# A change to a kernel

A Trainium2 kernel in raw Bass. Each change is traced through the code before it is run; then its result is given, and at the end why.

## The inputs

From the reference program:

~~~python
kernel_name = 'mk_gnn_preln_d2_gnn_r64_a4eb6a'
~~~

The reference program's inputs, by name, type and shape:

~~~text
x: float32 [100000, 64]
src: int32 [25000]
dst: int32 [25000]
edge_attr_32: float32 [25000, 32]
edge_attr_64: float32 [25000, 64]
edge_weight: float32 [25000]
node_vec: float32 [100000]
L0_gnn_mW1: float32 [160, 128]
L0_gnn_mb1: float32 [128]
L0_gnn_mW2: float32 [128, 64]
L0_gnn_mb2: float32 [64]
L0_gnn_uW1: float32 [128, 128]
L0_gnn_ub1: float32 [128]
L0_gnn_uW2: float32 [128, 64]
L0_gnn_ub2: float32 [64]
L1_gnn_W: float32 [192, 128]
L1_gnn_b: float32 [128]
L1_gnn_g1: float32 [128]
L1_gnn_b1: float32 [128]
L1_gnn_g2: float32 [64]
L1_gnn_b2: float32 [64]
~~~

## The kernel

This version passes the check below. Parts that the changes do not touch are left out, as marked.

~~~python
from contextlib import ExitStack
import concourse.bass as bass
from concourse import mybir
F32 = mybir.dt.float32
I32 = mybir.dt.int32
BF16 = mybir.dt.bfloat16
ALU = mybir.AluOpType
ACT = mybir.ActivationFunctionType
X = mybir.AxisListType.X
P = 128
D = 64
H = 128
N = 100000
E = 25000
J = 16
CHUNK = P * J
CHUNKS = -(-N // CHUNK)
NP = CHUNKS * CHUNK
GT = 4
GROUP = GT * P
GROUPS = -(-E // GROUP)
EP = GROUPS * GROUP
TILES = GROUPS * GT
DUMP = NP
ROWS = NP + GROUP + (EP - E)
EPS = 1e-5
assert GROUPS % 2 == 1 and CHUNKS % 2 == 1
def known(n):
    return isinstance(n, int)
def await_(eng, s, n):
    if not known(n) or n > 0:
        eng.wait_ge(s, n)
def build(nc, x, gat, key_cols, key_src, key_dst, ea32_t, ea64_t, edge_w, edge_w_cols, node_w, weights, out):
    agg = nc.dram_tensor("agg_table", [ROWS, D], F32, kind="Internal").ap()
    ctab = nc.dram_tensor("centred_table", [NP, D], F32, kind="Internal").ap()
    nsum = nc.dram_tensor("nsum_table", [ROWS, D], F32, kind="Internal").ap()
    chunk_rows = lambda t, g: t[bass.ds(g * CHUNK, CHUNK), :].rearrange("(p j) d -> p j d", j=J)
    ctx = ExitStack()
    with ctx:
        def sb(name, shape, dt=F32):
            return ctx.enter_context(nc.sbuf_tensor(name, shape, dt))
        def sem(name):
            return ctx.enter_context(nc.semaphore(name))
        bank = [ctx.enter_context(nc.psum_tensor(f"bank{i}", [P, 512], F32)) for i in range(8)]
        ident = sb("ident", [P, P])
        ones = sb("ones", [P, P])
        before = sb("before", [P, GROUP])
        dump_rows = sb("dump_rows", [P, GT], I32)
# ... lines 49 to 67 left out
        ew = sb("ew", [P, TILES])
        nw = sb("nw", [P, CHUNKS * J])
        wsum = sb("wsum", [P, 2])
        wsum_inv = sb("wsum_inv", [P, 2])
        m1 = sb("m1", [P, CHUNKS * J])
        r1 = sb("r1", [P, CHUNKS * J])
# ... lines 74 to 76 left out
        tmp = sb("tmp", [P, 8])
        A1 = sb("A1", [P, 1])
        B1 = sb("B1", [P, 1])
        A2 = sb("A2", [P, 2, D])
        B2 = sb("B2", [P, 2, D])
        coef = sb("coef", [P, 2])
        row_tmp = sb("row_tmp", [P, 4, D])
        kcols = sb("kcols", [P, 2, TILES], I32)
        kcolf = sb("kcolf", [P, 2, TILES])
        gidx = sb("gidx", [P, 2, 2 * GT], I32)
        krow = sb("krow", [P, 2, GROUP], I32)
        eat = sb("eat", [D, 2, GROUP])
        ewr = sb("ewr", [P, 2, GROUP])
        gx = sb("gx", [P, 2, 2 * GT, D])
        gc = sb("gc", [P, 2 * GT, D])
        gsq = sb("gsq", [P, 2 * GT, D])
        gh = sb("gh", [P, 2 * GT, D])
        gst = sb("gst", [P, 4, 2 * GT])
        ght = sb("ght", [P, GROUP])
        ghid = sb("ghid", [P, GROUP])
        gmsg = sb("gmsg", [P, GT, D])
        gtot = sb("gtot", [P, 2, GT, D])
        same = sb("same", [P, 2, GT, GROUP], BF16)
# ... lines 100 to 105 stand in the diff
        sidx = sb("sidx", [P, 2, GT], I32)
        big = sb("big", [P, EP])
        def area(i, shape=(J, D)):
            n = shape[0] * shape[1]
            return big[:, i * J * D:i * J * D + n].rearrange("p (a b) -> p a b", b=shape[1])
        zeros = area(20)
        bcj = lambda ap: ap.rearrange("p (a o) -> p a o", o=1).to_broadcast([P, ap.shape[1], D])
        bcd = lambda ap: ap.rearrange("p (a d) -> p a d", a=1).to_broadcast([P, J, D])
        chain = [sem("dve_chain"), 0]
        s_const = sem("s_const")
        s_cpool = sem("s_cpool")
        s_zero = sem("s_zero")
        s_wdve = sem("s_wdve")
        s_wpe = sem("s_wpe")
        s_cdve = sem("s_cdve")
        NLOADS = 18
        def setup_sync(sp):
            W = weights
            loads = [
                (w_msg1[:, :], W["mW1"][0:P, :]), (w_msg1e[:, :], W["mW1"][P:P + 32, :]),
                (b_msg1[:, :], W["mb1"].rearrange("(p a) -> p a", a=1)), (w_msg2[:, :], W["mW2"]),
                (b_msg2[:, :], W["mb2"].partition_broadcast(P)), (w_upd1[:, :], W["uW1"]),
                (b_upd1[:, :], W["ub1"].rearrange("(p a) -> p a", a=1)), (w_upd2[:, 0:D], W["uW2"]),
# ... lines 129 to 135 left out
            assert len(loads) == NLOADS
# ... lines 137 to 151 left out
        def setup_vector(dve):
# ... lines 153 to 156 left out
            nc.vector.memset(zeros, 0.0).then_inc(s_zero, 1)
# ... lines 158 to 172 left out
            link(nc.vector.tensor_copy(wsum[:, :], bank[0][:, 0:2]))
# ... lines 174 to 177 left out
        def setup_tensor(pe):
# ... lines 179 to 181 left out
            nc.tensor.matmul(bank[0][:, 0:2], ones[:, :], tmp[:, 1:3], start=True, stop=True).then_inc(s_wpe, 1)
        s_step = sem("s_step")
        s_gi = [sem(f"s_gi{b}") for b in range(2)]
        s_ga = [sem(f"s_ga{b}") for b in range(2)]
        s_gx = [sem(f"s_gx{b}") for b in range(2)]
        s_c = sem("s_c")
        s_sq = sem("s_sq")
        s_ss = sem("s_ss")
        s_std = sem("s_std")
        s_h = sem("s_h")
        s_tp = sem("s_tp")
        s_ht = sem("s_ht")
        s_m1 = sem("s_m1")
        s_hid = sem("s_hid")
        s_m2 = sem("s_m2")
        s_msg = sem("s_msg")
        s_hi = sem("s_hi")
        s_rest = sem("s_rest")
        s_mid = sem("s_mid")
        s_low = sem("s_low")
        s_same = sem("s_same")
        s_sidx = sem("s_sidx")
        s_m3 = sem("s_m3")
        s_tot = sem("s_tot")
        s_sc = sem("s_sc")
# ... lines 207 to 214 stand in the diff
                sp.dma_start(gidx[:, b, :], gat[bass.ds(g, 1), :, :].rearrange("g p c -> (g p) c")).then_inc(s_gi[b], 16)
            def load(b, g):
                await_(sp, s_same, g - 1)
# ... lines 218 to 228 stand in the diff
                             zeros.rearrange("p j d -> p (j d)")[:, 0:n]).then_inc(s, 16)
            def zero_nsum(g):
                sp.dma_start(chunk_rows(nsum, g), zeros).then_inc(s_znsum, 16)
# ... lines 232 to 252 stand in the diff
                indices(u + 1, 0, u * 2 + 2)
                load(1, u * 2 + 1)
                zero_nsum(u * 2 + 1)
            load(0, GROUPS - 1)
            zero_nsum(CHUNKS - 1)
            zero_tail(nsum, s_znsum)
        def edges0_gpsimd(pool):
            def gather(b, ks):
                for k in ks:
                    pool.indirect_dma_start(gx[:, b, k, :], None, x,
                                            bass.IndirectOffsetOnAxis(gidx[:, b, k:k + 1], 0)).then_inc(s_gx[b], 16)
            def gather_start(u, b, g):
                pool.wait_ge(s_gi[b], 16 * (u + 1))
                await_(pool, s_c, g - 1)
# ... lines 267 to 295 stand in the diff
            ch = sem("p1_chain")
            chm = sem("p1_msg_chain")
            PER = 8
            def msg(b, g):
                dve.wait_ge(s_m2, g + 1)
# ... lines 301 to 308 stand in the diff
            def low(g):
                dve.wait_ge(s_mid, g + 1)
                nc.vector.tensor_tensor(gparts[:, 0, 2, :, :], grest[:, :, :], gparts[:, 0, 1, :, :], ALU.subtract).then_inc(s_low, 1)
            def group(u, b, g):
                k = [0]
                def link(ins):
                    k[0] += 1
                    ins.then_inc(ch, 1)
                    dve.wait_ge(ch, g * PER + k[0])
                rows = gx[:, b, :, :]
                bc = lambda i: gst[:, i, :].rearrange("p (a o) -> p a o", o=1).to_broadcast([P, 2 * GT, D])
                dve.wait_ge(s_gx[b], 128 * (u + 1))
                await_(dve, s_h, g)
                link(nc.vector.reduce_sum(gst[:, 0, :], rows, X))
                link(nc.vector.tensor_scalar(gst[:, 1, :], gst[:, 0, :], 1.0 / D, None, ALU.mult))
                nc.vector.tensor_tensor(gc[:, :, :], rows, bc(1), ALU.subtract).then_inc(s_c, 1)
                dve.wait_ge(s_ga[b], 32 * (u + 1))
                await_(dve, s_m3, g - 1)
                for j in range(GT):
                    half = HALF * (j // 2)
                    ins = nc.vector.tensor_scalar(same[:, b, j, 0:HALF], krow[:, b, half:half + HALF],
                                                  kcolf[:, 0, bass.ds(g * GT + j, 1)], None, ALU.is_equal)
                ins.then_inc(s_same, 1)
# ... lines 332 to 340 left out
                link(nc.vector.reciprocal(gst[:, 0, :], gst[:, 3, :]))
                link(nc.vector.scalar_tensor_tensor(out=dumped[:, b, :], in0=cnt[:, 0, :], scalar=1.0,
                                                    in1=dump_f[:, :], op0=ALU.min, op1=ALU.mult))
                await_(dve, s_tp, g)
                nc.vector.scalar_tensor_tensor(out=gh[:, :, :], in0=gc[:, :, :], scalar=0.0, in1=bc(0),
                                               op0=ALU.max, op1=ALU.mult).then_inc(s_h, 1)
                if not known(g) or g > 0:
                    msg(1 - b, g - 1)
                    low(g - 1)
                assert k[0] == PER
            group(0, 0, 0)
            group(0, 1, 1)
            with dve.Fori(1, GROUPS // 2) as u:
                for b in range(2):
                    group(u, b, u * 2 + b)
            group(GROUPS // 2, 0, GROUPS - 1)
            msg(0, GROUPS - 1)
            low(GROUPS - 1)
        def edges0_scalar(act):
            def late(b, g):
                act.wait_ge(s_msg, g + 1)
                await_(act, s_m3, g)
# ... lines 363 to 373 stand in the diff
                act.wait_ge(s_ss, g + 1)
                nc.scalar.activation(gst[:, 3, :], gst[:, 2, :], ACT.Sqrt, bias=eps_col[:, :],
                                     scale=1.0 / D).then_inc(s_std, 1)
                if not known(g) or g > 0:
                    late(1 - b, g - 1)
# ... lines 379 to 395 stand in the diff
                pe.wait_ge(s_same, g + 1)
                await_(pe, s_tot, g)
                for i in range(GT):
                    pair = i // 2 * 2
                    for j in (pair, pair + 1):
                        for part in range(3):
                            ins = nc.tensor.matmul(bank[3][:, D * i:D * i + D],
                                                   same[:, b, j, P * (i - pair):P * (i - pair) + P],
                                                   gparts[:, 0, part, j, :], start=(j == pair and part == 0),
                                                   stop=(j == pair + 1 and part == 2))
                ins.then_inc(s_m3, 1)
            def group(u, b, g):
                pe.wait_ge(s_h, g + 1)
                for j in range(GT):
                    ins = nc.tensor.transpose(bank[0][:, P * j:P * j + P],
                                              gh[:, 2 * j:2 * j + 2, :].rearrange("p a d -> p (a d)"), ident[:, :])
                ins.then_inc(s_tp, 1)
                if not known(g) or g > 0:
                    sums(1 - b, g - 1)
                pe.wait_ge(s_ht, g + 1)
                pe.wait_ge(s_ga[b], 32 * (u + 1))
                nc.tensor.matmul(bank[1][:, :], w_msg1[:, :], ght[:, :], start=True, stop=False)
                nc.tensor.matmul(bank[1][:, :], w_msg1e[:, :], eat[0:32, b, :], start=False, stop=True).then_inc(s_m1, 1)
                pe.wait_ge(s_hid, g + 1)
                for j in range(GT):
                    ins = nc.tensor.matmul(bank[2][:, D * j:D * j + D], ghid[:, P * j:P * j + P], w_msg2[:, :],
                                           start=True, stop=True)
                ins.then_inc(s_m2, 1)
            group(0, 0, 0)
            group(0, 1, 1)
            with pe.Fori(1, GROUPS // 2) as u:
# ... lines 427 to 429 left out
            sums(0, GROUPS - 1)
# ... lines 431 to 455 left out
        ha = [area(10, (J, 2 * D)), area(12, (J, 2 * D))]
        hts = [area(14, (4, P))[:, :, :], area(15, (4, P))]
        hids = [area(16, (4, P)), area(17, (4, P))]
        nst = big[:, 18 * J * D:18 * J * D + 16 * J].rearrange("p (a j) -> p a j", j=J)
        Q = J // 4
        LAST = CHUNKS - 1
        def periods(eng, period):
            period(0, 0, 0)
            period(0, 1, 1)
            with eng.Fori(1, CHUNKS // 2 - 1) as u:
                for b in range(2):
                    period(u, b, u * 2 + b)
            for g in range(CHUNKS - 3, CHUNKS):
                period(g // 2, g % 2, g)
        def has(g):
            return not known(g) or 0 <= g <= LAST
        def nodes0_sync(sp):
            def load_x(u, b, g):
                await_(sp, s_nc, g - 1)
                sp.dma_start(xin[b], chunk_rows(x, g)).then_inc(s_nx[b], 16)
            def load_a(u, b, g):
                await_(sp, s_ntp, 4 * (g - 1))
                sp.dma_start(ha[b][:, :, D:2 * D], chunk_rows(agg, g)).then_inc(s_na[b], 16)
            def period(u, b, g):
# ... lines 480 to 484 left out
                sp.dma_start(chunk_rows(ctab, g), c1[b]).then_inc(s_nst[b], 16)
            load_x(0, 0, 0)
            load_x(0, 1, 1)
            sp.wait_ge(s_sc, 64 * GROUPS)
# ... lines 489 to 511 left out
        def nodes0_vector(dve):
            cha = sem("p2_chain_sum")
            chb = sem("p2_chain_h")
            def mean(u, b, g):
# ... lines 516 to 520 left out
                nc.vector.tensor_scalar(m1[:, bass.ds(g * J, J)], nst[:, 0, :], 1.0 / D, None, ALU.mult)
# ... lines 522 to 532 left out
            def update(u, b, g, q):
                o = bank[4 + q][:, 0:Q * (D + 1)].rearrange("p (j e) -> p j e", e=D + 1)
# ... lines 535 to 539 left out
                means = m1[:, bass.ds(g * J + Q * q, Q)]
# ... lines 541 to 548 left out
            def scale(g):
                dve.wait_ge(s_nstd1, g + 1)
                nc.vector.reciprocal(r1[:, bass.ds(g * J, J)], nst[:, 8, :])
# ... lines 552 to 575 left out
        def nodes0_scalar(act):
# ... lines 577 to 583 left out
            def turned(g, q):
                act.wait_ge(s_ntp, 4 * g + q + 1)
                nc.scalar.copy(hts[q % 2], bank[q % 2][:, :].rearrange("p (a b) -> p a b", b=P)).then_inc(s_nht, 1)
            def hidden(g, q):
                act.wait_ge(s_nm1, 4 * g + q + 1)
                nc.scalar.activation(hids[q % 2], bank[2 + q % 2][:, :].rearrange("p (a b) -> p a b", b=P), ACT.Relu,
# ... lines 590 to 626 left out
        def nodes0_tensor(pe):
            def turn(b, g, q):
                await_(pe, s_nht, 4 * g + q - 1)
                for j in range(4):
                    ins = nc.tensor.transpose(bank[q % 2][:, P * j:P * j + P], ha[b][:, 4 * q + j, :], ident[:, :])
                ins.then_inc(s_ntp, 1)
            def first(g, q):
                pe.wait_ge(s_nht, 4 * g + q + 1)
                await_(pe, s_nhid, 4 * g + q - 1)
                nc.tensor.matmul(bank[2 + q % 2][:, :], w_upd1[:, :], hts[q % 2].rearrange("p a b -> p (a b)"),
                                 start=True, stop=True).then_inc(s_nm1, 1)
            def second(g, q):
                pe.wait_ge(s_nhid, 4 * g + q + 1)
                await_(pe, s_nc1, 4 * (g - 1) + q + 1)
                for j in range(4):
                    ins = nc.tensor.matmul(bank[4 + q][:, (D + 1) * j:(D + 1) * (j + 1)], hids[q % 2][:, j, :],
# ... lines 643 to 647 left out
            def period(u, b, g):
                turn(b, g, 2)
                first(g, 1)
                second(g, 0)
                turn(b, g, 3)
                first(g, 2)
# ... lines 654 to 657 left out
                first(g, 3)
                second(g, 2)
                if has(g + 1):
                    turn(1 - b, g + 1, 1)
                    first(g + 1, 0)
                second(g, 3)
            pe.wait_ge(s_tot, GROUPS)
# ... lines 665 to 668 left out
            first(0, 0)
# ... lines 670 to 684 left out
        def edges1_sync(sp):
            def indices(u, b, g):
                await_(sp, s_ex[b], 128 * u)
                sp.dma_start(gidx[:, b, :], gat[bass.ds(g, 1), :, :].rearrange("g p c -> (g p) c")).then_inc(s_ei[b], 16)
            def load(b, g):
                await_(sp, s_em, g - 1)
                await_(sp, s_esame, g - 1)
                sp.dma_start(eat[:, b, :], ea64_t[:, bass.ds(g * GROUP, GROUP)]).then_inc(s_ea[b], 16)
                sp.dma_start(krow[:, b, :], key_src[bass.ds(g * GROUP, GROUP)].partition_broadcast(P)).then_inc(s_ea[b], 16)
                await_(sp, s_es, g - 1)
                sp.dma_start(ewr[:, b, :], edge_w[bass.ds(g * GROUP, GROUP)].partition_broadcast(P)).then_inc(s_ew[b], 16)
            indices(0, 0, 0)
            indices(0, 1, 1)
            load(0, 0)
            indices(1, 0, 2)
            load(1, 1)
            with sp.Fori(1, GROUPS // 2) as u:
                indices(u, 1, u * 2 + 1)
                load(0, u * 2)
                indices(u + 1, 0, u * 2 + 2)
                load(1, u * 2 + 1)
            load(0, GROUPS - 1)
        def edges1_gpsimd(pool):
            def gather(u, b, g):
                pool.wait_ge(s_ei[b], 16 * (u + 1))
                await_(pool, s_eh, g - 1)
                pool.sem_inc(s_step, 1)
                for k in range(2 * GT):
                    pool.indirect_dma_start(gx[:, b, k, :], None, ctab,
                                            bass.IndirectOffsetOnAxis(gidx[:, b, k:k + 1], 0)).then_inc(s_ex[b], 16)
            pool.wait_ge(s_nst[0], 16 * (CHUNKS // 2 + 1))
            pool.wait_ge(s_nst[1], 16 * (CHUNKS // 2))
            gather(0, 0, 0)
            gather(0, 1, 1)
            with pool.Fori(1, GROUPS // 2) as u:
                for b in range(2):
                    gather(u, b, u * 2 + b)
            gather(GROUPS // 2, 0, GROUPS - 1)
        def edges1_vector(dve):
# ... lines 724 to 726 left out
            def sums(u, b, g):
                dve.wait_ge(s_et, g + 1)
                dve.wait_ge(s_ew[b], 16 * (u + 1))
                t = tbuf[:, b, :]
                await_(dve, cht, 2 * g)
                nc.vector.tensor_tensor_reduce(out=same_out[:, :], in0=t, in1=ewr[:, b, :], scale=1.0,
                                               scalar=s1[:, 1 - b:2 - b], op0=ALU.mult, op1=ALU.add,
                                               accum_out=s1[:, b:b + 1]).then_inc(cht, 1)
                dve.wait_ge(cht, 2 * g + 1)
                nc.vector.tensor_tensor_reduce(out=ghid[:, :], in0=same_out[:, :], in1=t, scale=1.0,
                                               scalar=s2[:, 1 - b:2 - b], op0=ALU.mult, op1=ALU.add,
                                               accum_out=s2[:, b:b + 1]).then_inc(cht, 1)
                nc.vector.tensor_copy(big[:, bass.ds(g * GROUP, GROUP)], t).then_inc(s_es, 1)
            def group(u, b, g):
# ... lines 741 to 748 left out
                for j in range(GT):
                    ins = nc.vector.tensor_scalar(same[:, 0, j, :], krow[:, b, :], kcolf[:, 1, bass.ds(g * GT + j, 1)],
# ... lines 751 to 755 left out
                nc.vector.scalar_tensor_tensor(
                    out=gh[:, :, :], in0=gx[:, b, :, :], scalar=0.0,
                    in1=gst[:, 0, :].rearrange("p (a o) -> p a o", o=1).to_broadcast([P, 2 * GT, D]),
                    op0=ALU.max, op1=ALU.mult).then_inc(s_eh, 1)
                if not known(g) or g > 0:
                    sums(u - 1 + b, 1 - b, g - 1)
# ... lines 762 to 770 left out
                nc.vector.tensor_tensor(sidx_src[:, bass.ds(g * GT, GT)], cnt[:, 1, :],
                                        kcolf[:, 1, bass.ds(g * GT, GT)], ALU.max)
                assert k[0] == PER
            dve.wait_ge(s_znsum, 16 * (CHUNKS + 1))
            group(0, 0, 0)
            group(0, 1, 1)
            with dve.Fori(1, GROUPS // 2) as u:
# ... lines 778 to 780 left out
            sums(GROUPS // 2, 0, GROUPS - 1)
        def edges1_scalar(act):
            def kept(b, g):
                act.wait_ge(s_em, g + 1)
                await_(act, s_es, g - 1)
                nc.scalar.activation(tbuf[:, b, :], bank[1][:, :], ACT.Identity, bias=b_gate[:, :]).then_inc(s_et, 1)
            def group(u, b, g):
                act.wait_ge(s_ex[b], 128 * (u + 1))
                await_(act, s_ess, g)
                nc.scalar.activation(gsq[:, :, :], gx[:, b, :, :], ACT.Square).then_inc(s_esq, 1)
                act.wait_ge(s_ess, g + 1)
                nc.scalar.activation(gst[:, 3, :], gst[:, 2, :], ACT.Sqrt, bias=eps_col[:, :], scale=1.0 / D).then_inc(s_estd, 1)
                if not known(g) or g > 0:
                    kept(1 - b, g - 1)
                act.wait_ge(s_etp, g + 1)
                nc.scalar.copy(ght[:, :], bank[0][:, :]).then_inc(s_eht, 1)
            group(0, 0, 0)
            group(0, 1, 1)
            with act.Fori(1, GROUPS // 2) as u:
# ... lines 800 to 803 left out
        def edges1_tensor(pe):
            def group(u, b, g):
                pe.wait_ge(s_eh, g + 1)
                for j in range(GT):
                    ins = nc.tensor.transpose(bank[0][:, P * j:P * j + P],
                                              gh[:, 2 * j:2 * j + 2, :].rearrange("p a d -> p (a d)"), ident[:, :])
                ins.then_inc(s_etp, 1)
                pe.wait_ge(s_eht, g + 1)
                pe.wait_ge(s_ea[b], 32 * (u + 1))
                await_(pe, s_et, g)
                nc.tensor.matmul(bank[1][:, :], w_gate[:, :], ght[:, :], start=True, stop=False)
                nc.tensor.matmul(bank[1][:, :], w_gatee[:, :], eat[:, b, :], start=False, stop=True).then_inc(s_em, 1)
            pe.wait_ge(s_nhid, 4 * CHUNKS)
            group(0, 0, 0)
            group(0, 1, 1)
            with pe.Fori(1, GROUPS // 2) as u:
# ... lines 820 to 870 left out
        halves = [bank[b][:, :].rearrange("p (j e) -> p j e", e=P) for b in range(2)]
        def gates_sync(sp):
            def load(u, b, g):
                await_(sp, s_fsame, g - 1)
                sp.dma_start(krow[:, b, :], key_src[bass.ds(g * GROUP, GROUP)].partition_broadcast(P)).then_inc(s_fi[b], 16)
            sp.wait_ge(s_esame, GROUPS)
            load(0, 0, 0)
            load(0, 1, 1)
            with sp.Fori(1, GROUPS // 2) as u:
                for b in range(2):
                    load(u, b, u * 2 + b)
            load(GROUPS // 2, 0, GROUPS - 1)
        def gates_gpsimd(pool):
            def scatter(b, g):
                pool.wait_ge(s_ftot, g + 1)
                pool.wait_ge(s_fsidx, g + 1)
                await_(pool, s_fsc, 64 * g)
                pool.sem_inc(s_step, 1)
                for k in range(GT):
                    pool.indirect_dma_start(nsum, bass.IndirectOffsetOnAxis(sidx[:, b, k:k + 1], 0),
                                            gtot[:, b, k, :], None, compute_op=ALU.add).then_inc(s_fsc, 16)
            pool.wait_ge(s_znsum, 16 * (CHUNKS + 1))
            scatter(0, 0)
            scatter(1, 1)
            with pool.Fori(1, GROUPS // 2) as u:
                for b in range(2):
                    scatter(b, u * 2 + b)
            scatter(0, GROUPS - 1)
        def gates_vector(dve):
            ch = sem("p4_chain")
            PER = 3
            def group(u, b, g):
                k = [0]
                def link(ins):
                    k[0] += 1
                    ins.then_inc(ch, 1)
                    dve.wait_ge(ch, g * PER + k[0])
                dve.wait_ge(s_fe, g + 1)
                link(nc.vector.tensor_scalar(one_f, exp_f, 1.0, None, ALU.add))
                link(nc.vector.reciprocal(sig_f, one_f))
                dve.wait_ge(s_fl, g + 1)
                link(nc.vector.scalar_tensor_tensor(out=soft_c, in0=halves[b][:, :, D:P], scalar=0.0, in1=log_c,
                                                    op0=ALU.max, op1=ALU.add))
                nc.vector.tensor_tensor(gmsg[:, :, :], soft_c, sig_f, ALU.mult).then_inc(s_fmsg, 1)
                dve.wait_ge(s_fi[b], 16 * (u + 1))
                await_(dve, s_fm, g - 1)
                for j in range(GT):
                    ins = nc.vector.tensor_scalar(same[:, b, j, :], krow[:, b, :], kcolf[:, 1, bass.ds(g * GT + j, 1)],
                                                  None, ALU.is_equal)
                ins.then_inc(s_fsame, 1)
                dve.wait_ge(s_fhi, g + 1)
                nc.vector.tensor_tensor(grest[:, :, :], gmsg[:, :, :], gparts[:, b, 0, :, :], ALU.subtract).then_inc(s_frest, 1)
                await_(dve, s_fsc, 64 * (g - 1))
                nc.vector.tensor_copy(sidx[:, b, :], sidx_src[:, bass.ds(g * GT, GT)]).then_inc(s_fsidx, 1)
                dve.wait_ge(s_fmid, g + 1)
                nc.vector.tensor_tensor(gparts[:, b, 2, :, :], grest[:, :, :], gparts[:, b, 1, :, :],
                                        ALU.subtract).then_inc(s_flow, 1)
                assert k[0] == PER
            group(0, 0, 0)
            group(0, 1, 1)
            with dve.Fori(1, GROUPS // 2) as u:
# ... lines 932 to 934 left out
        def gates_scalar(act):
            affs = [ght, ghid]
            def gate(b, g):
                await_(act, s_ftp, g - 1)
                nc.scalar.activation(affs[b][:, :], big[:, bass.ds(g * GROUP, GROUP)], ACT.Identity, bias=B1[:, :],
# ... lines 940 to 950 left out
            def sums(b, g):
                act.wait_ge(s_fm, g + 1)
                await_(act, s_fsc, 64 * (g - 1))
                nc.scalar.copy(gtot[:, b, :, :], bank[3][:, 0:GT * D].rearrange("p (j d) -> p j d", d=D)).then_inc(s_ftot, 1)
            def group(u, b, g):
                if not known(g) or g + 2 < GROUPS:
                    gate(b, g + 2)
                act.wait_ge(s_fmsg, g + 1)
                await_(act, s_fm, g - 1)
                nc.scalar.copy(gparts[:, b, 0, :, :], gmsg[:, :, :]).then_inc(s_fhi, 1)
                if not known(g) or g + 1 < GROUPS:
                    exps(1 - b, g + 1)
                act.wait_ge(s_frest, g + 1)
                nc.scalar.copy(gparts[:, b, 1, :, :], grest[:, :, :]).then_inc(s_fmid, 1)
                if not known(g) or g + 1 < GROUPS:
                    logs(g + 1)
                if not known(g) or g > 0:
                    sums(1 - b, g - 1)
# ... lines 969 to 977 left out
            with act.Fori(1, GROUPS // 2 - 1) as u:
# ... lines 979 to 982 left out
            sums(0, GROUPS - 1)
        def gates_tensor(pe):
            affs = [ght, ghid]
            def turn(b, g):
                pe.wait_ge(s_fg, g + 1)
                await_(pe, s_fmsg, g - 1)
                for j in range(GT):
                    ins = nc.tensor.transpose(bank[b][:, P * j:P * j + P], affs[b][:, P * j:P * j + P], ident[:, :])
                ins.then_inc(s_ftp, 1)
            def group(u, b, g):
                if not known(g) or g + 2 < GROUPS:
                    turn(b, g + 2)
                pe.wait_ge(s_flow, g + 1)
                pe.wait_ge(s_fsame, g + 1)
                await_(pe, s_ftot, g)
                for i in range(GT):
                    for j in range(GT):
                        for part in range(3):
                            ins = nc.tensor.matmul(bank[3][:, D * i:D * i + D], same[:, b, j, P * i:P * i + P],
                                                   gparts[:, b, part, j, :], start=(j == 0 and part == 0),
                                                   stop=(j == GT - 1 and part == 2))
                ins.then_inc(s_fm, 1)
# ... lines 1005 to 1008 left out
            with pe.Fori(1, GROUPS // 2 - 1) as u:
# ... lines 1010 to 1034 left out
        HJ = J // 2
        assert CHUNKS % RING == 1
        def ring_chunks(eng, chunk):
            for g in range(RING):
                chunk(0, g, g)
            with eng.Fori(1, CHUNKS // RING) as u:
                for r in range(RING):
                    chunk(u, r, u * RING + r)
            chunk(CHUNKS // RING, 0, LAST)
        def moments_sync(sp):
            def load(u, r, g):
                await_(sp, s_vsq, g - RING + 1)
                await_(sp, s_vprod, g - RING + 1)
                await_(sp, s_vprod2, g - RING + 1)
                sp.dma_start(vin[r], chunk_rows(nsum, g)).then_inc(s_vx[r], 16)
            sp.wait_ge(s_fg, GROUPS)
            sp.wait_ge(s_fsc, 64 * GROUPS)
            ring_chunks(sp, load)
        def moments_gpsimd(pool):
            def product(u, r, g):
                pool.wait_ge(s_vx[r], 16 * (u + 1))
                await_(pool, s_vacc, g - 1)
                pool.sem_inc(s_step, 1)
                nc.gpsimd.tensor_tensor(vprod[r % 2][:, 0:POOL_J, :], vin[r][:, 0:POOL_J, :],
                                        bcj(nw[:, bass.ds(g * J, POOL_J)]), ALU.mult).then_inc(s_vprod, 1)
            ring_chunks(pool, product)
        def moments_scalar(act):
            def square(u, r, g):
# ... lines 1063 to 1065 left out
                nc.scalar.copy(vw[r % 2], nw[:, bass.ds(g * J, J)]).then_inc(s_vsq, 1)
# ... lines 1067 to 1069 left out
        def moments_vector(dve):
            def product(u, r, g):
                dve.wait_ge(s_vx[r], 16 * (u + 1))
                await_(dve, s_vacc, g - 1)
                nc.vector.tensor_tensor(vprod[r % 2][:, POOL_J:J, :], vin[r][:, POOL_J:J, :],
                                        bcj(nw[:, bass.ds(g * J + POOL_J, J - POOL_J)]), ALU.mult).then_inc(s_vprod2, 1)
# ... lines 1076 to 1080 left out
            def chunk(u, r, g):
                product(u, r, g)
                if not known(g) or g > 0:
# ... lines 1084 to 1093 left out
            dve.wait_ge(s_vm, CHUNKS)
            for h in range(2):
                ins = nc.vector.tensor_tensor(
                    vdiag[0:J, h * HJ:h * HJ + HJ, :], bank[h][0:J, :].rearrange("p (j d) -> p j d", d=D),
                    ident[0:J, h * HJ:h * HJ + HJ].rearrange("p (j o) -> p j o", o=1).to_broadcast([J, HJ, D]), ALU.mult)
            ins.then_inc(s_vdiag, 1)
            dve.wait_ge(s_vrow, 2)
            for i in range(2):
                link(nc.vector.reduce_sum(row_tmp[:, 2 + i, :], bank[2 + i][:, :].rearrange("p (j d) -> p d j", d=D), X))
# ... lines 1103 to 1114 left out
            for i in range(2):
                nc.vector.tensor_copy(coef[:, i:i + 1], bank[4 + i][:, 0:1]).then_inc(s_vcols, 1)
        def moments_tensor(pe):
            def weigh(u, r, g):
                pe.wait_ge(s_vsq, g + 1)
                for h in range(2):
                    ins = nc.tensor.matmul(bank[h][0:J, :], vw[r % 2],
                                           vsq[r % 2][:, h * HJ:h * HJ + HJ, :].rearrange("p j d -> p (j d)"),
                                           start=known(g) and g == 0, stop=known(g) and g == LAST)
# ... lines 1124 to 1126 left out
            pe.wait_ge(s_vacc, CHUNKS)
            for h in range(2):
                ins = nc.tensor.matmul(bank[2][:, :], ones[:, :],
# ... lines 1130 to 1133 left out
            for h in range(2):
                ins = nc.tensor.matmul(bank[3][:, :], ones[0:J, :],
                                       vdiag[0:J, h * HJ:h * HJ + HJ, :].rearrange("p j d -> p (j d)"),
# ... lines 1137 to 1139 left out
            for i, c in enumerate((A2, B2)):
                ins = nc.tensor.transpose(bank[4 + i][:, 0:P], c[:, :, :].rearrange("p a d -> p (a d)"), ident[:, :])
# ... lines 1142 to 1169 left out
        def output_sync(sp):
            def load_c(b, g):
                await_(sp, s_ox1, g - 1)
                await_(sp, s_oh, g - 1)
                sp.dma_start(cin[b], chunk_rows(ctab, g)).then_inc(s_oc[b], 16)
            def load_n(b, g):
                await_(sp, s_oturn, 2 * (g - 1))
                sp.dma_start(sin[b], chunk_rows(nsum, g)).then_inc(s_on[b], 16)
            def store(b, g):
                sp.wait_ge(s_oo, g + 1)
                sp.dma_start(chunk_rows(out, g), oo[b]).then_inc(s_ost[b], 16)
# ... lines 1181 to 1187 left out
            sp.wait_ge(s_vprod, CHUNKS)
            sp.wait_ge(s_vprod2, CHUNKS)
            sp.wait_ge(s_vm, CHUNKS)
# ... lines 1191 to 1197 left out
            sp.wait_ge(s_ost[0], 16 * (CHUNKS // 2 + 1))
            sp.wait_ge(s_ost[1], 16 * (CHUNKS // 2))
        def output_gpsimd(pool):
            def x1(u, b, g):
                pool.wait_ge(s_oc[b], 16 * (u + 1))
                await_(pool, s_oo, g - 1)
                pool.sem_inc(s_step, 1)
                nc.gpsimd.tensor_tensor(ox1[b], cin[b], bcj(m1[:, bass.ds(g * J, J)]), ALU.add).then_inc(s_ox1, 1)
# ... lines 1206 to 1215 left out
            total(CHUNKS // 2, 0, LAST)
        def output_vector(dve):
            def h(u, b, g):
                dve.wait_ge(s_oc[b], 16 * (u + 1))
                await_(dve, s_oz, 2 * (g - 1))
                nc.vector.scalar_tensor_tensor(out=oh[b], in0=cin[b], scalar=0.0, in1=bcj(r1[:, bass.ds(g * J, J)]),
                                               op0=ALU.max, op1=ALU.mult).then_inc(s_oh, 1)
            def argument(b, g):
                for q in range(2):
# ... lines 1225 to 1229 left out
                    nc.vector.tensor_tensor(half(oz[b], q), bank[2 + 2 * b + q][:, :].rearrange("p (j d) -> p j d", d=D),
# ... lines 1231 to 1246 left out
        def output_scalar(act):
            def affine(g, q):
                act.wait_ge(s_oturn, 2 * g + q + 1)
                await_(act, s_oback, 2 * (g - 1) + q + 1)
                nc.scalar.activation(aff[q].rearrange("p j d -> p (j d)"), bank[q][:, :], ACT.Identity,
# ... lines 1252 to 1271 left out
        def output_tensor(pe):
            def turn(u, b, g):
                pe.wait_ge(s_on[b], 16 * (u + 1))
                for q in range(2):
                    await_(pe, s_oaff, 2 * (g - 1) + q + 1)
                    for i in range(pairs):
                        j = q * HJ + 2 * i
                        ins = nc.tensor.transpose(bank[q][:, P * i:P * i + P],
                                                  sin[b][:, j:j + 2, :].rearrange("p a d -> p (a d)"), ident[:, :])
                    ins.then_inc(s_oturn, 1)
            def back(b, g, q):
                pe.wait_ge(s_oaff, 2 * g + q + 1)
                await_(pe, s_oz, 2 * (g - 2) + q + 1)
                for i in range(pairs):
                    ins = nc.tensor.transpose(bank[2 + 2 * b + q][:, P * i:P * i + P],
# ... lines 1287 to 1351 left out
def kernel(**inputs):
# ... lines 1353 to 1356 left out
    def padded(v, rows, fill=None):
        more = np.zeros((rows - v.shape[0],) + v.shape[1:], v.dtype)
# ... lines 1359 to 1364 left out
    cols = lambda v: np.ascontiguousarray(v.reshape(TILES, P).T)
    ends = [padded(a[k], EP).reshape(GROUPS, GT, P) for k in ("src", "dst")]
    arrays = {
# ... lines 1368 to 1376 left out
        "node_w": np.ascontiguousarray(
            padded(a["node_vec"], NP).reshape(CHUNKS, P, J).transpose(1, 0, 2).reshape(P, CHUNKS * J)),
    }
    nc = bacc.Bacc("TRN2", target_bir_lowering=False, num_devices=1)
    def given(name, v):
        return nc.dram_tensor(name, v.shape, mybir.dt.from_np(v.dtype), kind="ExternalInput").ap()
# ... lines 1383 to 1391 left out
~~~

## The check

Each version is built for the chip and then run in the instruction-level simulator with its race detector on. The run must end, and the outputs must be finite and agree with the reference within bounds. A version can fail by a data race, a semaphore race, a deadlock, NaN or inf, wrong values, a read of memory that it has not written, or a refusal by the build. The simulator fills memory that was never written with NaN and refuses most reads of bytes that still belong to an earlier tile.

## Change 1, to the kernel above

~~~diff
--- before.py
+++ after.py
@@ -100,6 +100,7 @@
         same_out = sb("same_out", [P, GROUP])
         gparts = sb("gparts", [P, 2, 3, GT, D], BF16)
         grest = sb("grest", [P, GT, D])
+        sidx_dst = sb("sidx_dst", [P, TILES], I32)
         sidx_src = sb("sidx_src", [P, TILES], I32)
         cnt = sb("cnt", [P, 2, GT])
         dumped = sb("dumped", [P, 2, GT])
@@ -207,8 +208,15 @@
         s_zagg = sem("s_zagg")
         s_znsum = sem("s_znsum")
         HALF = GT // 2 * P
-        ZCHUNKS = 7
-        assert CHUNKS % ZCHUNKS == 0 and CHUNKS == GROUPS
+        LEAD = 9
+        CATCH = 4
+        LAG = LEAD - CATCH
+        STEADY = LEAD + CATCH
+        ZPART = CHUNKS // (LEAD - 2)
+        assert 3 * CATCH == STEADY - 1 and CHUNKS % (LEAD - 2) == 0 and CHUNKS == GROUPS and LEAD % 2 == 1 and CATCH % 2 == 0
+        s_astep = sem("s_astep")
+        s_stage = sem("s_stage")
+        tots = big[:, 0:GROUPS * GT * D].rearrange("p (j d) -> p j d", d=D)
         def edges0_sync(sp):
             def indices(u, b, g):
                 await_(sp, s_gx[b], 128 * u)
@@ -218,11 +226,12 @@
                 await_(sp, s_m1, g - 1)
                 sp.dma_start(krow[:, b, :], key_dst[bass.ds(g * GROUP, GROUP)].partition_broadcast(P)).then_inc(s_ga[b], 16)
                 sp.dma_start(eat[0:32, b, :], ea32_t[:, bass.ds(g * GROUP, GROUP)]).then_inc(s_ga[b], 16)
-            def zero_agg(k):
-                rows = agg[k * ZCHUNKS * CHUNK:(k + 1) * ZCHUNKS * CHUNK, :]
-                sp.dma_start(rows.rearrange("(k p j) d -> p k (j d)", p=P, j=J),
-                             zeros.rearrange("p j (a d) -> p a (j d)", a=1).to_broadcast([P, ZCHUNKS, J * D])
-                             ).then_inc(s_zagg, 16)
+            def zero_agg(first, end):
+                if first == 0:
+                    sp.dma_start(chunk_rows(agg, 0), zeros).then_inc(s_zagg, 16)
+                with sp.Fori(max(first, 1), end) as c:
+                    sp.wait_ge(s_zagg, 16 * c)
+                    sp.dma_start(chunk_rows(agg, c), zeros).then_inc(s_zagg, 16)
             def zero_tail(table, s):
                 n = (ROWS - NP) * D // P
                 sp.dma_start(table[NP:ROWS, :].rearrange("r d -> (r d)").rearrange("(p f) -> p f", f=n),
@@ -232,21 +241,17 @@
             indices(0, 0, 0)
             indices(0, 1, 1)
             load(0, 0)
-            load(1, 1)
             sp.wait_ge(s_zero, 1)
             zero_tail(agg, s_zagg)
-            zero_agg(0)
-            indices(1, 0, 2)
-            for k in range(1, CHUNKS // ZCHUNKS - 1):
-                zero_agg(k)
-            indices(1, 1, 3)
-            load(0, 2)
-            zero_agg(CHUNKS // ZCHUNKS - 1)
-            indices(2, 0, 4)
-            load(1, 3)
-            for g in range(4):
-                zero_nsum(g)
-            with sp.Fori(2, GROUPS // 2) as u:
+            for g in range(2, STEADY):
+                if g < LEAD:
+                    zero_agg((g - 2) * ZPART, (g - 1) * ZPART)
+                indices(g // 2, g % 2, g)
+                load((g - 1) % 2, g - 1)
+                if g >= LEAD:
+                    for c in range(3 * (g - LEAD), 3 * (g - LEAD) + 3):
+                        zero_nsum(c)
+            with sp.Fori(STEADY // 2, GROUPS // 2) as u:
                 indices(u, 1, u * 2 + 1)
                 load(0, u * 2)
                 zero_nsum(u * 2)
@@ -267,29 +272,41 @@
                 pool.sem_inc(s_step, 1)
             def scatter(b, g, pair):
                 if pair == 0:
-                    pool.wait_ge(s_tot, g + 1)
-                    pool.wait_ge(s_sidx, g + 1)
+                    pool.wait_ge(s_stage, g + 1)
                 await_(pool, s_sc, 64 * g + 32 * pair)
                 pool.sem_inc(s_step, 1)
                 for k in (2 * pair, 2 * pair + 1):
                     pool.indirect_dma_start(agg, bass.IndirectOffsetOnAxis(sidx[:, b, k:k + 1], 0),
                                             gtot[:, b, k, :], None, compute_op=ALU.add).then_inc(s_sc, 16)
+            def lead(u, b, g):
+                gather_start(u, b, g)
+                gather(b, range(8))
+            def catch_up(u, b, g):
+                gather_start(u, b, g)
+                for k in range(4):
+                    gather(b, (2 * k, 2 * k + 1))
+                    scatter(k // 2, 2 * (g - LEAD) + k // 2, k % 2)
             def both(u, b, g):
                 gather_start(u, b, g)
                 gather(b, range(4))
-                scatter(1 - b, g - 3, 0)
+                scatter(1 - b, g - LAG, 0)
                 gather(b, range(4, 8))
-                scatter(1 - b, g - 3, 1)
-            for g in range(3):
-                gather_start(g // 2, g % 2, g)
-                gather(g % 2, range(8))
-            pool.wait_ge(s_zagg, 16 * (CHUNKS // ZCHUNKS + 1))
-            both(1, 1, 3)
-            with pool.Fori(2, GROUPS // 2) as u:
+                scatter(1 - b, g - LAG, 1)
+            lead(0, 0, 0)
+            lead(0, 1, 1)
+            with pool.Fori(1, LEAD // 2) as u:
+                for b in range(2):
+                    lead(u, b, u * 2 + b)
+            lead(LEAD // 2, 0, LEAD - 1)
+            pool.wait_ge(s_zagg, 16 * (CHUNKS + 1))
+            for g in range(LEAD, STEADY):
+                catch_up(g // 2, g % 2, g)
+            both(STEADY // 2, 1, STEADY)
+            with pool.Fori(STEADY // 2 + 1, GROUPS // 2) as u:
                 for b in range(2):
                     both(u, b, u * 2 + b)
             both(GROUPS // 2, 0, GROUPS - 1)
-            for g in range(GROUPS - 3, GROUPS):
+            for g in range(GROUPS - LAG, GROUPS):
                 scatter(g % 2, g, 0)
                 scatter(g % 2, g, 1)
         def edges0_vector(dve):
@@ -301,8 +318,7 @@
                 nc.vector.tensor_tensor(
                     gmsg[:, :, :], bank[2][:, 0:GT * D].rearrange("p (j d) -> p j d", d=D),
                     b_msg2[:, :].rearrange("p (a d) -> p a d", a=1).to_broadcast([P, GT, D]), ALU.add).then_inc(s_msg, 1)
-                await_(dve, s_sc, 64 * (g - 1))
-                nc.vector.tensor_tensor(sidx[:, b, :], dumped[:, b, :],
+                nc.vector.tensor_tensor(sidx_dst[:, bass.ds(g * GT, GT)], dumped[:, b, :],
                                         kcolf[:, 0, bass.ds(g * GT, GT)], ALU.max).then_inc(s_sidx, 1)
                 dve.wait_ge(s_hi, g + 1)
                 nc.vector.tensor_tensor(grest[:, :, :], gmsg[:, :, :], gparts[:, 0, 0, :, :], ALU.subtract).then_inc(s_rest, 1)
@@ -363,11 +379,23 @@
                 nc.scalar.copy(gparts[:, 0, 0, :, :], gmsg[:, :, :]).then_inc(s_hi, 1)
                 act.wait_ge(s_rest, g + 1)
                 nc.scalar.copy(gparts[:, 0, 1, :, :], grest[:, :, :]).then_inc(s_mid, 1)
-            def sums(b, g):
+            def sums(g):
                 act.wait_ge(s_m3, g + 1)
+                nc.scalar.copy(tots[:, bass.ds(g * GT, GT), :],
+                               bank[3][:, 0:GT * D].rearrange("p (j d) -> p j d", d=D)).then_inc(s_tot, 1)
+            def stage(b, g):
+                act.wait_ge(s_tot, g + 1)
+                act.wait_ge(s_sidx, g + 1)
                 await_(act, s_sc, 64 * (g - 1))
-                nc.scalar.copy(gtot[:, b, :, :], bank[3][:, 0:GT * D].rearrange("p (j d) -> p j d", d=D)).then_inc(s_tot, 1)
+                act.sem_inc(s_astep, 1)
+                nc.scalar.copy(gtot[:, b, :, :], tots[:, bass.ds(g * GT, GT), :])
+                nc.scalar.copy(sidx[:, b, :], sidx_dst[:, bass.ds(g * GT, GT)]).then_inc(s_stage, 1)
             def group(u, b, g):
+                if known(g) and LEAD - 1 <= g < STEADY - 1:
+                    stage(0, 2 * (g - LEAD + 1))
+                    stage(1, 2 * (g - LEAD + 1) + 1)
+                if not known(g) and in_steady or known(g) and g >= STEADY - 1:
+                    stage(b, g - LAG + 1)
                 act.wait_ge(s_c, g + 1)
                 await_(act, s_ss, g)
                 nc.scalar.activation(gsq[:, :, :], gc[:, :, :], ACT.Square).then_inc(s_sq, 1)
@@ -379,17 +407,26 @@
                 act.wait_ge(s_tp, g + 1)
                 nc.scalar.copy(ght[:, :], bank[0][:, :]).then_inc(s_ht, 1)
                 if not known(g) or g > 0:
-                    sums(1 - b, g - 1)
+                    sums(g - 1)
                 act.wait_ge(s_m1, g + 1)
                 nc.scalar.activation(ghid[:, :], bank[1][:, :], ACT.Relu, bias=b_msg1[:, :]).then_inc(s_hid, 1)
+            in_steady = False
             group(0, 0, 0)
             group(0, 1, 1)
-            with act.Fori(1, GROUPS // 2) as u:
+            with act.Fori(1, (LEAD - 1) // 2) as u:
+                for b in range(2):
+                    group(u, b, u * 2 + b)
+            for g in range(LEAD - 1, STEADY - 1):
+                group(g // 2, g % 2, g)
+            in_steady = True
+            with act.Fori((STEADY - 1) // 2, GROUPS // 2) as u:
                 for b in range(2):
                     group(u, b, u * 2 + b)
             group(GROUPS // 2, 0, GROUPS - 1)
             late(0, GROUPS - 1)
-            sums(0, GROUPS - 1)
+            sums(GROUPS - 1)
+            for g in range(GROUPS - LAG + 1, GROUPS):
+                stage(g % 2, g)
         def edges0_tensor(pe):
             def sums(b, g):
                 pe.wait_ge(s_low, g + 1)
~~~

### Trace

1. The hunks, in order.
 - A new SBUF tensor `sidx_dst` [128, 196] int32.
 - New constants `LEAD`, `CATCH`, `LAG`, `STEADY`, `ZPART`; semaphores `s_astep` and `s_stage`; a view `tots` of `big`.
 - `zero_agg` becomes a loop of one-chunk DMAs with a wait on `s_zagg`.
 - The sync queue's opening is reordered, and its steady loop starts at `STEADY // 2`.
 - Pool gets `lead`, `catch_up` and `both` with lag 5, and waits on `s_stage`.
 - Vector writes `sidx_dst` instead of `sidx` and drops its `s_sc` wait.
 - ACT's `sums` writes `tots`; `stage` copies `tots` to `gtot` and `sidx_dst` to `sidx`; the group loop is split.

2. Constants. CHUNKS = ceil(100000/2048) = 49 and GROUPS = ceil(25000/512) = 49. LEAD 9, CATCH 4, LAG 5, STEADY 13, ZPART 49 // 7 = 7. The assert holds: 12 == 12, 49 % 7 == 0, 9 is odd, 4 is even. `sidx_dst` adds 784 bytes per partition, which is small.

3. Coverage on sync. Indices 0 and 1 come first, the Python loop gives 2 to 12, and the Fori from u = 6 gives 13, 14 up to 47, 48. Loads are 0, then 1 to 11, then 12 to 47, then 48. `zero_nsum` does 0 to 11 in g = 9..12, then 12 to 47, then 48: 49 chunks plus the tail, so `s_znsum` reaches 800 = 16 * (CHUNKS + 1). `zero_agg` covers 0-6, 7-13, up to 42-48; with the tail `s_zagg` reaches 800, the value pool waits for. The counts agree.

4. Coverage on pool. `lead` handles 0, 1, 2 to 7 and 8. `catch_up` at g = 9, 10, 11, 12 scatters groups (0,1), (2,3), (4,5), (6,7), with slot k // 2 equal to parity. `both(6, 1, 13)` scatters group 8 from slot 0; g = 48 scatters 43 from slot 1; the tail does 44 to 48. Each group is scattered once, in ascending order, so `await_(pool, s_sc, 64 * g + 32 * pair)` demands every earlier scatter.

5. Coverage on ACT. Groups 8 to 11 stage (0,1), (2,3), (4,5), (6,7). The Fori from u = 6 covers g = 12 to 47, staging 8 to 43; g = 48 stages 44; the end stages 45 to 48. In the first Fori, `in_steady` is False and g is not known, so nothing is staged. Slots match parity because 4 is even.

6. Can the ring of pool and ACT deadlock? ACT group 8 stages 0 and 1 with no `s_sc` wait. ACT group 9 stages 2 and 3, needing `s_sc` 64 and 128: scatters 0 and 1, issued in `catch_up(9)`. That needs `s_c` >= 8 and stages 0 and 1, all earlier. Group 12 stages 8 and needs 448, up to scatter 6 in `catch_up(12)`, which needs `s_c` >= 11 (vector group 10) and stage 6 from ACT group 11. In steady state stage(g-4) needs scatter g-6 from `both(g-1)`, which needs vector group g-3 and stage g-6, issued at ACT group g-2. Each need lies earlier, so the ring turns. Sync's `zero_agg` waits only on its own DMAs.

7. Who writes `gtot` and `sidx` before the scatter reads them? `stage` waits `s_tot` >= g+1 and `s_sidx` >= g+1, then issues two copies, with the increment on the second. The Trainium skill's tensor page makes ScalarE a strict FIFO, and its semaphore fires on completion, so `s_stage` covers both. Slot reuse waits `s_sc` >= 64(g-1), which includes scatter g-2. Pool does not issue scatter g-1 before that value, so those increments cannot fill it early. Indices of at most about 100,950 pass exactly through fp32.

8. Vector's dropped wait. `sidx_dst` has a separate column block per group, so no scatter reads what is overwritten. `dumped[:, b, :]` is written again only later on the same engine, behind its `link` waits.

9. Does `tots` collide inside `big`? It covers elements 0 to 12543; `zeros` covers 20480 to 21503, so they are disjoint. In the next phase `ha` starts at 10240. Its DMA half follows `sp.wait_ge(s_sc, 64 * GROUPS)`, hence follows every stage. The h half depends on `s_nstd`, presumably from ACT after `stage(0, 48)`; the producer is in left-out lines.
 `load_x` into `xin` is issued earlier, after `load(0, 48)` waits `s_m1` >= 48. By then ACT has passed stage 43, so elements below 11264 have been read. Vector enters the next phase after `s_mid` 49, after stage 44, so elements below 11520 are free. Where `xin` and `c1` lie is left out; areas below 10 would be safe.

10. PSUM. `sums(g)` reads bank 3 after `s_m3`, and PE overwrites only after `await_(pe, s_tot, g)`. This handshake keeps its counts.

11. The `s_zagg` wait. Before chunk c, sync does `sp.wait_ge(s_zagg, 16 * c)`. The tail went first, so for c = 1 two DMAs, the tail and chunk 0, are issued while the threshold is 16. For c = 48, 49 DMAs are issued and the threshold is 768. Can different increments meet it? The skill's DMA page says two DMAs in flight on one semaphore can fill each other's count, and completion on one queue is not FIFO. So the wait does not say which DMA landed. Does anything rest on it? The chunks write disjoint rows from a constant source, and the scatters wait for the full 800. Data is therefore safe; the wait only throttles. Whether the detector objects to a throttle with two DMAs of one queue in flight is not settled by the printed lines, and it remains the main risk.

12. Weighing. Index coverage, slot reuse and ring order all close. The riskiest new access is the reuse of `gtot` and `sidx` by `stage`, closed by `await_(act, s_sc, 64 * (g - 1))`. The remaining doubt is a semaphore race at `sp.wait_ge(s_zagg, 16 * c)`, followed at a distance by the unseen areas of `big`. The forecast is a pass, with a semaphore race as the alternative.

Verdict before the run: it passes the check (chance of passing: 64 in 100).

### Result

The version failed with a semaphore race.

~~~text
SemaphoreRace: SP (I-5811) waits for semaphore $134 s_zagg >= 16, which can be met by SP (I-76) (incremented it to 16) and also by SP (I-77) (incremented it to 32): on hardware the wait may pass after either.
~~~

## Trying a fix

Step 11 found it: with c = 1, `sp.wait_ge(s_zagg, 16 * c)` asks for 16 while the tail and chunk 0, I-76 and I-77 in the message, are both unordered. Each wait must count all c + 1 earlier DMAs. No other printed wait shows this slip.

~~~diff
--- before.py
+++ after.py
@@ -231,5 +231,5 @@
                     sp.dma_start(chunk_rows(agg, 0), zeros).then_inc(s_zagg, 16)
                 with sp.Fori(max(first, 1), end) as c:
-                    sp.wait_ge(s_zagg, 16 * c)
+                    sp.wait_ge(s_zagg, 16 * (c + 1))
                     sp.dma_start(chunk_rows(agg, c), zeros).then_inc(s_zagg, 16)
             def zero_tail(table, s):
~~~

Before chunk c exactly c + 1 DMAs have been issued, so 16 * (c + 1) counts them all and every later increment follows the wait. For c = 48 it asks for 784, and chunk 48 brings the total to the 800 that Pool awaits. No deadlock arises, because these waits need only earlier DMAs. The remaining risk is a hidden collision in the unseen areas of `big`. Chance of passing: 84 in 100.

The patched version passed the check.

The run confirms that counting all c + 1 earlier DMAs cures the semaphore race and that nothing else in the check fails; the patched version was not run on a chip. The loop of one-chunk DMAs, the lead and the staging all stay. What it gives up is overlap: after chunk 0, each chunk of `agg` is issued only once the tail and every earlier chunk have landed, though their rows are disjoint.

## Why change 1 failed

For a wait for at least a count on a DMA semaphore, an increment outside the count is safe only when it is ordered after the wait or after the increments that the wait counted. The Trainium skill's DMA page gives the reason: DMAs in flight finish in no fixed order and fill each other's count. Before the change the printed lines have no intermediate wait on `s_zagg`; there Pool alone waits on it, for the full total.

On a chip no data rests on the intermediate wait: the chunks write disjoint rows from constant `zeros`, and pool waits for the full 800 before any scatter. By the code, only the checker objects (not run on a chip).

The trace in hindsight. Step 11 named the wait, the two DMAs and the threshold, then treated "Does anything rest on it?" as what decides and left the detector's view open. The check lists "a semaphore race" as a failure beside "a data race", with no condition that data depend on it. The printed order, `zero_tail(agg, s_zagg)` before `zero_agg`, showed the surplus before the run; without the tail's increment the same wait would have had an exact count. Step 12 should therefore have ranked the semaphore race first and forecast a failure.

The coverage in steps 3 to 5 recounts correctly. Step 9 is off by one: `load(0, 48)` runs `await_(sp, s_m1, g - 1)`, which asks for 47 and not 48, so ACT is only known to have passed stage 42 and only elements below 11008 are known to have been read. Its remark that areas below 10 would be safe still holds.

To carry over. When a change adds an intermediate wait on a DMA semaphore, compare its threshold with every increment that can reach that semaphore before the wait passes; if one outside the count is ordered neither after the wait nor after the increments that the wait counts, this checker reports a semaphore race even where no data depends on the wait.
